# A change to a kernel

A Trainium2 kernel in raw Bass. Each change is traced through the code before it is run; then its result is given, and at the end why.

## The inputs

From the reference program:

~~~python
kernel_name = 'mk_conv_seq_d2_conv_nchw512_r4_c5bf84'
~~~

The reference program's inputs, by name, type and shape:

~~~text
x: float32 [8, 128, 32, 32]
L0_conv_ln1_g: float32 [128]
L0_conv_ln1_b: float32 [128]
L0_conv_in_w: float32 [384, 128]
L0_conv_in_b: float32 [384]
L0_conv_out_w: float32 [128, 128]
L0_conv_out_b: float32 [128]
L0_conv_ln2_g: float32 [128]
L0_conv_ln2_b: float32 [128]
L0_conv_fc1_w: float32 [256, 128]
L0_conv_fc1_b: float32 [256]
L0_conv_fc2_w: float32 [128, 256]
L0_conv_fc2_b: float32 [128]
L1_conv_wq: float32 [64, 128]
L1_conv_bq: float32 [64]
L1_conv_wk: float32 [64, 128]
L1_conv_bk: float32 [64]
L1_conv_wv: float32 [64, 128]
L1_conv_bv: float32 [64]
L1_conv_wo: float32 [128, 64]
L1_conv_bo: float32 [128]
~~~

## The kernel

This version passes the check below. Parts that the changes do not touch are left out, as marked.

~~~python
from contextlib import ExitStack
import concourse.bass as bass
from concourse import mybir
F32 = mybir.dt.float32
F32R = mybir.dt.float32r
BF16 = mybir.dt.bfloat16
ACT = mybir.ActivationFunctionType
ALU = mybir.AluOpType
AXIS_X = mybir.AxisListType.X
IMAGES, C, SIDE = 8, 128, 32
WIN = 8
KEYS = WIN * WIN
TOKENS = SIDE * SIDE
HALF = TOKENS // 2
WH = HALF // KEYS
PAIRS = WH // 2
HEADS, DH = 8, 16
QUADS = 4
HIDDEN = 256
E = 64
EPS = 1e-5
SCORE_SCALE = DH ** -0.5
VB = DH + 1
# ... lines 24 to 33 left out
    def half(self, c):
        return Half(self, c)
# ... lines 36 to 41 left out
        self.loop, self.c, self.par = loop, c, c % 2
# ... lines 43 to 48 left out
def build(nc, x, ln1_g, ln1_b, in_w, in_b, out_w, out_b, ln2_g, ln2_b, fc1_w, fc1_b, fc2_w, fc2_b,
          wq, bq, wk, bk, wv, bv, wo, bo, out):
    ctx = ExitStack()
    with ctx:
        def sb(name, shape, dt=F32):
            return ctx.enter_context(nc.sbuf_tensor(name, shape, dt))
        def sem(name):
            return ctx.enter_context(nc.semaphore(name))
        def sems(name, n):
            return [sem(f"{name}{k}") for k in range(n)]
        in_w_rows = sb("in_w_rows", [128, 3, C])
        out_w_rows = sb("out_w_rows", [128, C])
        fc1_rows = sb("fc1_rows", [128, 2, C])
        fc2_rows = sb("fc2_rows", [128, HIDDEN])
        kv_rows = sb("kv_rows", [2 * E, C])
        wo_rows = sb("wo_rows", [C, E])
        wq_rows = sb("wq_rows", [E, C])
        cols = sb("cols", [128, 16])
        G1, B1, G2, B2, INB, OUTB, FC1B, FC2B, BO, BQ = 0, 1, 2, 3, 4, 7, 8, 10, 11, 12
        kv_bias = sb("kv_bias", [128, 2 * E])
        wT = sb("wT", [128, 10, C])
        w_full = sb("w_full", [128, 7, C])
        wh = sb("wh", [128, 7, C], F32R)
        wl = sb("wl", [128, 7, C], F32R)
        wv_cols = sb("wv_cols", [128, C])
        qkv_b = sb("qkv_b", [128, 3])
        fc1_b2 = sb("fc1_b2", [128, 2])
        out_b2 = sb("out_b2", [128, 1])
        head_a = sb("head_a", [128, 2])
# ... lines 78 to 84 stand in the diff
        mv1 = sb("mv1", [128, 4, 2])
        rstd1 = sb("rstd1", [128, 4])
        xn_tok = sb("xn_tok", [128, 4, C])
        xn = sb("xn", [C, HALF])
        xn_h = sb("xn_h", [C, HALF], F32R)
        xn_l = sb("xn_l", [C, HALF], F32R)
        q_h = sb("q_h", [C, HALF], F32R)
        q_l = sb("q_l", [C, HALF], F32R)
        k_h = sb("k_h", [C, HALF], F32R)
        k_l = sb("k_l", [C, HALF], F32R)
        v_tok = sb("v_tok", [128, PAIRS, C])
        qd_h = sb("qd_h", [C, 2, QUADS, HALF], F32R)
        qd_l = sb("qd_l", [C, 2, QUADS, HALF], F32R)
        kd_h = sb("kd_h", [C, 2, WH, 2, KEYS], F32R)
        kd_l = sb("kd_l", [C, 2, WH, 2, KEYS], F32R)
        vd = sb("vd", [128, 2, WH, 2, VB, QUADS])
        row_max = sb("row_max", [128, 2, HEADS])
        max_wide = sb("max_wide", [128, 2, HEADS, KEYS], BF16)
        probs = sb("probs", [128, 2, 2, QUADS, KEYS])
# ... lines 104 to 118 left out
        y2_h = sb("y2_h", [C, 2, HALF], F32R)
        y2_l = sb("y2_l", [C, 2, HALF], F32R)
        kv_tok = sb("kv_tok", [128, 2, 4, 2 * E])
        kvT = sb("kvT", [E, E])
        bT = sb("bT", [E, C])
        mT = sb("mT", [C, C])
        m_h = sb("m_h", [C, C], F32R)
        m_l = sb("m_l", [C, C], F32R)
        d_col = sb("d_col", [C, 1])
        out_sb = sb("out_sb", [C, 2, HALF])
        def bank(name, dt=F32):
            return ctx.enter_context(nc.psum_tensor(name, [128, 512], dt))
        p_score = bank("p_score")
        p_scoreT = bank("p_scoreT")
        p_attn = bank("p_attn")
# ... lines 134 to 144 stand in the diff
            sem("xT_ready"), sem("ln1_stats"), sem("ln1_mv"), sem("ln1_var"), sem("ln1_rstd"), sem("xn_tok_set"))
        xnT_ready, xn_high, xn_low, xn_full = sem("xnT_ready"), sem("xn_high"), sem("xn_low"), sem("xn_full")
        q_ready, q_high, q_low, k_ready, k_high, k_low = (
            sem("q_ready"), sem("q_high"), sem("q_low"), sem("k_ready"), sem("k_high"), sem("k_low"))
        v_ready, v_kept = sem("v_ready"), sem("v_kept")
        q_high_dma, q_low_dma, v_dma = sem("q_high_dma"), sem("q_low_dma"), sem("v_dma")
        kd_high, kd_ready = sems("kd_high", 2), sem("kd_ready")
        score_ready, max_ready, max_wide_ready = sems("score_ready", 4), sems("max_ready", 4), sems("max_wide_ready", 4)
        scoreT_ready, probs_ready = sems("scoreT_ready", 4), sems("probs_ready", 4)
        attn_ready, inv_ready, o_tok_ready = sems("attn_ready", 4), sems("inv_ready", 4), sems("o_tok_ready", 4)
        oT_ready, o_high, o_low, proj_ready, y1_ready = (
            sem("oT_ready"), sem("o_high"), sem("o_low"), sem("proj_ready"), sem("y1_ready"))
        yT_ready, ln2_stats, ln2_mv, ln2_var, ln2_rstd, yn_tok_set = (
            sem("yT_ready"), sem("ln2_stats"), sem("ln2_mv"), sem("ln2_var"), sem("ln2_rstd"), sem("yn_tok_set"))
        ynT_ready, yn_high, yn_low = sem("ynT_ready"), sem("yn_high"), sem("yn_low")
        fc1_ready, hid_high, hid_full, hid_low = sems("fc1_ready", 2), sems("hid_high", 2), sems("hid_full", 2), sems("hid_low", 2)
        fc2_ready, y2_ready, y2_high, y2_low = sem("fc2_ready"), sem("y2_ready"), sem("y2_high"), sem("y2_low")
        kv_ready, kv_kept = sem("kv_ready"), sem("kv_kept")
        kvT_ready, kvT_kept, bT_ready, bT_kept = sem("kvT_ready"), sem("kvT_kept"), sem("bT_ready"), sem("bT_kept")
        mT_ready, mT_kept, m_high, m_low, d_kept = sem("mT_ready"), sem("mT_kept"), sem("m_high"), sem("m_low"), sem("d_kept")
        fin_ready, fin_kept = sems("fin_ready", 2), sems("fin_kept", 2)
# ... lines 166 to 172 stand in the diff
            return half.rearrange("p (v win row c) -> p v win row c", v=2, win=4, row=WIN)[:, v]
        def in_rows(half, v):
            return half.rearrange("p (v row win c) -> p v win row c", v=2, row=WIN, win=4)[:, v]
        def images(eng, prologue, step_even, step_odd, epilogue):
            prologue(Loop(eng, 0))
            first, last = Loop(eng, 0), Loop(eng, IMAGES - 1)
            step_even(first, more=True, c=False)
            step_odd(first, more=True, d=False)
            with eng.Fori(1, IMAGES - 1) as i:
                body = Loop(eng, i)
                step_even(body, more=True, c=True)
                step_odd(body, more=True, d=True)
            step_even(last, more=False, c=True)
            step_odd(last, more=False, d=True)
            epilogue(last)
# ... lines 188 to 195 stand in the diff
            def load_x(h):
                src = x_rows[h.loop.number(1, h.c // 2), h.par]
                if h.follows(2):
                    sp.wait_ge(xT_ready, h.n(2))
                if h.follows(2):
                    sp.wait_ge(x_res_set, h.n(2))
# ... lines 202 to 208 stand in the diff
            load(kv_rows[0:E, :], wk)
            load(kv_rows[E:2 * E, :], wv)
# ... lines 211 to 221 stand in the diff
            def spread_q(h):
                sp.wait_ge(q_high, h.n())
                if h.follows(2):
                    sp.wait_ge(scoreT_ready[PAIRS - 1], h.n(2))
                for j in range(QUADS):
                    head_pair = slice(32 * j, 32 * j + 32)
                    sp.dma_start(qd_h[head_pair, h.par, j, :].bitcast(F32), q_h[head_pair, :].bitcast(F32)).then_inc(q_high_dma, 16)
                sp.wait_ge(q_low, h.n())
                for j in range(QUADS):
                    head_pair = slice(32 * j, 32 * j + 32)
                    sp.dma_start(qd_l[head_pair, h.par, j, :].bitcast(F32), q_l[head_pair, :].bitcast(F32)).then_inc(q_low_dma, 16)
            def spread_v(h):
                sp.wait_ge(v_kept, h.n())
                if h.follows(2):
                    sp.wait_ge(attn_ready[PAIRS - 1], h.n(2))
                slot = vd[:, h.par].rearrange("row (p win) a d j -> row p win a (d j)", win=2)
                for a in range(2):
                    for win in range(2):
                        sp.dma_start(slot[64 * a:64 * a + 64, :, win, a, 0:KEYS],
                                     v_tok[64 * win:64 * win + 64, :, 64 * a:64 * a + 64]).then_inc(v_dma, 16)
            def store(loop, c):
                for half in range(2):
                    dst = out.rearrange("b c (h row) win -> b h c (row win)", h=2)[loop.number(1, c), half]
# ... lines 245 to 254 stand in the diff
                spread_q(loop.half(1))
                spread_v(loop.half(1))
            def step_odd(loop, more, d):
                if more:
                    load_x(loop.half(3))
                    spread_q(loop.half(2))
                    spread_v(loop.half(2))
                if d:
                    store(loop, -1)
            def epilogue(loop):
                store(loop, 0)
                for half in range(2):
                    sp.wait_ge(out_dma[half], 16 * IMAGES)
            images(sp, prologue, step_even, step_odd, epilogue)
        @block.gpsimd
        def _(pool):
            pool.memset(ident[:], 0.0).then_inc(ident_set, 1)
            pool.wait_ge(ident_set, 1)
            pool.affine_select(out=ident[:], in_=ident[:], compare_op=ALU.not_equal, fill=1.0, base=0,
                               pattern=[[-1, 128]], channel_multiplier=1).then_inc(ident_set, 1)
# ... lines 275 to 280 stand in the diff
                pool.wait_ge(x_dma[h.par], h.of_parity(times=16))
                if h.follows(2):
                    pool.wait_ge(y1_ready, h.n(2))
                waited()
                for v in range(2):
                    last = pool.tensor_scalar(in_windows(x_res[:, h.par, :], v), in_rows(x_in[:, h.par, :], v),
                                              out_b2[:, 0:1], None, ALU.add)
                last.then_inc(x_res_set, 1)
            def rstd(h, mv, mv_set, var_set, out_, out_set, read):
                pool.wait_ge(mv_set, h.n())
                if h.follows(1):
                    pool.wait_ge(read, h.n(1))
                waited()
                pool.tensor_scalar(out_[:], mv[:, :, 1], EPS, None, ALU.add).then_inc(var_set, 1)
                pool.wait_ge(var_set, h.n())
                pool.tensor_tensor(out_[:], out_[:], minus_half[:], ALU.pow).then_inc(out_set, 1)
            def hidden_low(h, t):
                pool.wait_ge(hid_high[t], h.n())
                pool.wait_ge(hid_full[t], h.n())
                if h.follows(1):
                    pool.wait_ge(fc2_ready, h.n(1))
                pool.tensor_tensor(hid_l[:, t], hid[:, t], hid_h[:, t].bitcast(F32), ALU.subtract).then_inc(hid_low[t], 1)
            def y2_low_part(h):
                pool.wait_ge(y2_high, h.n())
                pool.tensor_tensor(y2_l[:, h.par], y2[:], y2_h[:, h.par].bitcast(F32), ALU.subtract).then_inc(y2_low, 1)
            def rstd1_of(h):
                rstd(h, mv1, ln1_mv, ln1_var, rstd1, ln1_rstd, xn_tok_set)
            def rstd2_of(h):
# ... lines 309 to 317 stand in the diff
                    y2_low_part(tail)
                if with_c:
                    rstd2_of(c)
                if with_a:
                    residual(a)
                if with_next:
                    rstd1_of(next_a)
                if with_c:
                    hidden_low(c, 0)
                    hidden_low(c, 1)
            def step_even(loop, more, c):
                step(loop, loop.half(0), True, more, c, c)
            def step_odd(loop, more, d):
                step(loop, loop.half(1), more, more, True, d)
            def epilogue(loop):
                c = loop.half(1)
                y2_low_part(loop.half(0))
                rstd2_of(c)
                hidden_low(c, 0)
                hidden_low(c, 1)
                y2_low_part(c)
            images(pool, prologue, step_even, step_odd, epilogue)
        @block.tensor
        def _(pe):
            def three_passes(dst, blocks, moving):
                passes = [(weight, moving_part) for (b_h, b_l), (m_h, m_l) in zip(blocks, moving)
                          for weight, moving_part in ((b_h, m_h), (b_h, m_l), (b_l, m_h))]
                for k, (weight, moving_part) in enumerate(passes):
                    last = pe.matmul(dst, weight, moving_part, start=k == 0, stop=k == len(passes) - 1)
# ... lines 347 to 367 stand in the diff
                    pe.wait_ge(v_kept, h.n(1))
                for t in range(4):
                    last = pe.transpose(p_a[0][:, C * t:C * t + C], x_in[:, h.par, C * t:C * t + C], ident[:])
                last.then_inc(xT_ready, 1)
            def a_back(h):
                pe.wait_ge(xn_tok_set, h.n())
                if h.follows(1):
                    pe.wait_ge(k_high, h.n(1))
                if h.follows(1):
                    pe.wait_ge(k_low, h.n(1))
                for t in range(4):
                    last = pe.transpose(p_a[1][:, C * t:C * t + C], xn_tok[:, t, :], ident[:])
                last.then_inc(xnT_ready, 1)
            def a_q(h):
# ... lines 382 to 387 left out
            def a_v(h):
                pe.wait_ge(q_high, h.n())
                pe.wait_ge(q_low, h.n())
                for p in range(PAIRS):
                    last = pe.matmul(p_a[0][:, C * p:C * p + C], xn[:, C * p:C * p + C], wv_cols[:],
                                     start=True, stop=True)
                last.then_inc(v_ready, 1)
            def b_score(h, p):
                if p == 0:
                    pe.wait_ge(q_high_dma, h.n(times=16 * QUADS))
# ... lines 398 to 403 left out
                for j in range(QUADS):
                    for win, rows in ((1, 2 * KEYS), (0, KEYS)):
                        last = pe.matmul(p_score[0:rows, 2 * KEYS * j:2 * KEYS * (j + 1)],
                                         qd_h[:, h.par, j, 2 * KEYS * p:2 * KEYS * p + rows],
                                         kd_h[:, h.par, 2 * p + win], start=True, stop=True)
                last.then_inc(score_ready[p], 1)
            def b_scoreT(h, p):
                pe.wait_ge(max_wide_ready[p], h.n())
                if p == 0:
                    pe.wait_ge(q_low_dma, h.n(times=16 * QUADS))
# ... lines 414 to 418 left out
                dst = p_scoreT[:].rearrange("row (win j q) -> row win j q", win=2, j=QUADS)
                for j in range(QUADS):
                    pe.matmul(dst[:, :, j, :], max_wide[:, p % 2, 2 * j:2 * j + 2, :],
                              neg_ident[:], start=j == 0, stop=False, skip_group_check=True)
                for win in range(2):
                    window = 2 * p + win
                    for k, (kd, qd) in enumerate(((kd_h, qd_h), (kd_h, qd_l), (kd_l, qd_h))):
                        last = pe.matmul(dst[:, win], kd[:, h.par, window], qd[:, h.par, :, KEYS * window:KEYS * (window + 1)],
                                         start=False, stop=win == 1 and k == 2, skip_group_check=True)
                last.then_inc(scoreT_ready[p], 1)
            def b_attn(h, p):
# ... lines 430 to 436 left out
                for win in range(2):
                    for j in range(QUADS):
                        last = pe.matmul(p_attn[64 * win:64 * win + 64, 2 * VB * j:2 * VB * (j + 1)],
                                         probs[:, p % 2, win, j, :],
                                         vd[:, h.par, 2 * p + win, :, :, j].rearrange("row a d -> row (a d)"),
                                         start=True, stop=True)
                last.then_inc(attn_ready[p], 1)
            def c_transpose(h):
# ... lines 445 to 449 left out
                for p in range(PAIRS):
                    last = pe.transpose(p_c[0][:, C * p:C * p + C], o_tok[:, p, :], ident[:])
                last.then_inc(oT_ready, 1)
            def c_project(h):
                pe.wait_ge(o_high, h.n())
                pe.wait_ge(o_low, h.n())
                three_passes(p_c[0][:], [weights(O_)], [(o_h[:], o_l[:])]).then_inc(proj_ready, 1)
            def c_yT(h):
                pe.wait_ge(y1_ready, h.n())
                for t in range(4):
                    last = pe.transpose(p_c[0][:, C * t:C * t + C], y1[:, h.par, C * t:C * t + C], ident[:])
                last.then_inc(yT_ready, 1)
            def c_back(h):
                pe.wait_ge(yn_tok_set, h.n())
                for t in range(4):
                    last = pe.transpose(p_c[0][:, C * t:C * t + C], yn_tok[:, t, :], ident[:])
                last.then_inc(ynT_ready, 1)
            def c_fc1(h, t):
# ... lines 468 to 472 left out
                three_passes(p_c[t][:], [weights(F1_ + t)], [(yn_h[:], yn_l[:])]).then_inc(fc1_ready[t], 1)
            def c_fc2(h):
# ... lines 475 to 478 left out
                three_passes(p_c[1][:], [weights(F2_), weights(F2_ + 1)],
                             [(hid_h[:, t], hid_l[:, t]) for t in range(2)]).then_inc(fc2_ready, 1)
            def c_kv(h):
                pe.wait_ge(y2_ready, h.n())
                for t in range(4):
                    last = pe.matmul(p_c[1][:, C * t:C * t + C], y2[:, C * t:C * t + C], wT[:, 8, :],
                                     start=True, stop=True)
                last.then_inc(kv_ready, 1)
            def d_kvT(loop, c):
# ... lines 488 to 490 left out
                for n in range(8):
                    tile = kv_tok[:, n // 4, n % 4]
                    last = pe.matmul(p_d[0:E, 0:E], tile[:, E:2 * E], tile[:, 0:E], start=n == 0, stop=n == 7)
                last.then_inc(kvT_ready, 1)
            def d_bT(loop, c):
                pe.wait_ge(kvT_kept, loop.image(c))
                pe.sem_inc(pe_waits, 1)
                pe.matmul(p_d[0:E, 0:C], kvT[:], wT[0:E, 9, :], start=True, stop=True).then_inc(bT_ready, 1)
            def d_mT(loop, c):
                pe.wait_ge(bT_kept, loop.image(c))
                pe.matmul(p_d[:, 0:C], wq_rows[:], bT[:], start=True, stop=True)
                pe.matmul(p_d[:, C:C + 1], bT[:], col(BQ, rows=E), start=True, stop=True).then_inc(mT_ready, 1)
            def d_final(loop, c, half):
                if half == 0:
                    pe.wait_ge(m_high, loop.image(c))
                    pe.wait_ge(m_low, loop.image(c))
                    pe.wait_ge(d_kept, loop.image(c))
                    pe.wait_ge(y2_low, loop.number(2, 2 * c + 2))
                else:
                    pe.wait_ge(fin_kept[0], loop.image(c))
                three_passes(p_d[:], [(m_h[:], m_l[:])], [(y2_h[:, half], y2_l[:, half])]).then_inc(fin_ready[half], 1)
            def prologue(loop):
# ... lines 513 to 525 stand in the diff
                if with_c:
                    c_transpose(c)
                if with_a:
                    a_back(a)
                b_score(b, 1)
                b_scoreT(b, 0)
                if with_c:
                    c_project(c)
                b_score(b, 2)
                if with_tail:
                    c_fc2(tail)
                b_attn(b, 0)
                if with_c:
                    c_yT(c)
                if with_a:
# ... lines 541 to 555 left out
                if with_d:
                    d_mT(loop, -1)
                if with_next:
                    a_transpose(next_a)
                if with_c:
                    c_back(c)
                b_attn(b, 2)
                if with_d:
                    d_final(loop, -1, 0)
                b_scoreT(b, 3)
                if with_c:
                    c_fc1(c, 0)
                    c_fc1(c, 1)
                if with_d:
                    d_final(loop, -1, 1)
# ... lines 571 to 576 stand in the diff
                c = loop.half(1)
                c_fc2(loop.half(0))
                c_transpose(c)
                c_kv(loop.half(0))
                c_project(c)
                c_yT(c)
                c_back(c)
                c_fc1(c, 0)
                c_fc1(c, 1)
                c_fc2(c)
                c_kv(c)
                d_kvT(loop, 0)
                d_bT(loop, 0)
                d_mT(loop, 0)
                d_final(loop, 0, 0)
# ... lines 592 to 594 left out
        def _(act):
            def load_exp_table(h):
                if h.follows(1):
                    act.wait_ge(exp_table, h.n(1))
                act.activation(table_sink[:, 0:1], ident[:, 0:1], ACT.Exp).then_inc(exp_table, 1)
            def load_silu_table(h):
                if h.follows(1):
                    act.wait_ge(silu_table, h.n(1))
                act.activation(table_sink[:, 1:2], ident[:, 0:1], ACT.Silu).then_inc(silu_table, 1)
            def a_xn(h):
# ... lines 605 to 609 left out
                for dst, done in ((xn_h, xn_high), (xn, xn_full)):
                    for v in range(2):
                        last = act.activation(in_windows(dst[:], v), in_rows(p_a[1][:], v), ACT.Copy)
                    last.then_inc(done, 1)
            def a_q(h):
                act.wait_ge(q_ready, h.n())
                if h.follows(1):
                    act.wait_ge(q_high_dma, h.n(1, times=16 * QUADS))
                act.activation(q_h[:], p_a[0][:], ACT.Identity, bias=qkv_b[:, 0:1]).then_inc(q_high, 1)
            def a_k(h):
# ... lines 620 to 624 left out
                act.activation(k_h[:], p_a[1][:], ACT.Identity, bias=qkv_b[:, 1:2]).then_inc(k_high, 1)
# ... lines 626 to 636 left out
            def b_exp(h, p):
# ... lines 638 to 643 left out
                act.activation(probs[:, p % 2], p_scoreT[:].rearrange("row (win j q) -> row win j q", win=2, j=QUADS),
                               ACT.Exp, scale=SCORE_SCALE).then_inc(probs_ready[p], 1)
# ... lines 646 to 655 left out
            def c_o(h):
# ... lines 657 to 659 left out
                act.activation(o_h[:], p_c[0][:], ACT.Copy).then_inc(o_high, 1)
            def c_yn(h):
# ... lines 662 to 664 left out
                act.activation(yn_h[:], p_c[0][:], ACT.Copy).then_inc(yn_high, 1)
            def c_silu(h, t):
                act.wait_ge(fc1_ready[t], h.n())
                if h.follows(1):
                    act.wait_ge(fc2_ready, h.n(1))
                if h.follows(1):
                    act.wait_ge(hid_low[t], h.n(1))
                act.activation(hid_h[:, t], p_c[t][:], ACT.Silu, bias=fc1_b2[:, t:t + 1]).then_inc(hid_high[t], 1)
                act.activation(hid[:, t], p_c[t][:], ACT.Silu, bias=fc1_b2[:, t:t + 1]).then_inc(hid_full[t], 1)
            def d_out(loop, c, half):
                act.wait_ge(fin_ready[half], loop.image(c))
                if loop.follows(c - 1):
                    act.wait_ge(out_dma[half], loop.image(c - 1, times=16))
                for v in range(2):
                    last = act.activation(in_rows(out_sb[:, half, :], v), in_windows(p_d[:], v), ACT.Identity,
                                          bias=d_col[:, 0:1])
                last.then_inc(fin_kept[half], 1)
# ... lines 682 to 687 stand in the diff
                a_q(a)
                a_k(a)
                a_k_block(a, 0)
                a_k_block(a, 1)
                a_v(a)
            def step(loop, b, with_a, with_next, with_c, with_tail, with_d):
                a, next_a, c, tail = loop.half(b.c + 1), loop.half(b.c + 2), loop.half(b.c - 1), loop.half(b.c - 2)
                if with_c:
                    c_o(c)
                load_exp_table(b)
                if with_a:
                    a_xn(a)
                b_exp(b, 0)
                b_widen(b, 2)
                if with_tail:
# ... lines 703 to 724 left out
            def step_even(loop, more, c):
                step(loop, loop.half(0), True, more, c, c, False)
            def step_odd(loop, more, d):
                step(loop, loop.half(1), more, more, True, d, d)
            def epilogue(loop):
                c = loop.half(1)
                c_y2(loop.half(0))
                c_o(c)
                c_yn(c)
                c_silu(c, 0)
                c_silu(c, 1)
                c_y2(c)
                d_out(loop, 0, 0)
                d_out(loop, 0, 1)
# ... lines 739 to 777 stand in the diff
                    last = dve.bn_stats(stats[:, t, :], src[:, C * t:C * t + C])
                last.then_inc(stats_set, 1)
                if h.follows(1):
                    dve.wait_ge(read, h.n(1))
                dve.wait_ge(stats_set, h.n())
                dve.sem_inc(dve_waits, 1)
                for t in range(4):
                    last = dve.bn_aggr(mv[:, t, :], stats[:, t, :])
                last.then_inc(mv_set, 1)
            def normalise(h, dst, src, mv, rstd, rstd_set, done, read):
                dve.wait_ge(rstd_set, h.n())
                if h.follows(1):
                    dve.wait_ge(read, h.n(1))
                for t in range(4):
                    last = dve.tensor_scalar(dst[:, t, :], src[:, C * t:C * t + C], mv[:, t, 0:1], rstd[:, t:t + 1],
                                             ALU.subtract, ALU.mult)
                last.then_inc(done, 1)
# ... lines 795 to 798 left out
            def a_xn(h):
# ... lines 800 to 802 left out
                for v in range(2):
                    last = dve.tensor_tensor(in_windows(xn_l[:], v), in_rows(p_a[1][:], v),
                                             in_windows(xn_h[:].bitcast(F32), v), ALU.subtract)
                last.then_inc(xn_low, 1)
            def a_q(h):
                dve.wait_ge(q_high, h.n())
                if h.follows(1):
                    dve.wait_ge(q_low_dma, h.n(1, times=16 * QUADS))
                dve.scalar_tensor_tensor(q_l[:], p_a[0][:], qkv_b[:, 0:1], q_h[:].bitcast(F32),
                                         ALU.add, ALU.subtract).then_inc(q_low, 1)
            def a_k(h):
# ... lines 814 to 816 left out
                dve.scalar_tensor_tensor(k_l[:], p_a[1][:], qkv_b[:, 1:2], k_h[:].bitcast(F32),
                                         ALU.add, ALU.subtract).then_inc(k_low, 1)
            def a_k_low_blocks(h):
# ... lines 820 to 822 left out
                for a in range(2):
                    last = dve.tensor_scalar(kd_l[:, h.par, :, a, :],
                                             k_l[:].bitcast(F32).rearrange("p (win k) -> p win k", k=KEYS),
                                             head_a[:, a:a + 1], None, ALU.mult)
                last.then_inc(kd_ready, 1)
            def b_max(h, p):
# ... lines 829 to 834 left out
                dve.tensor_reduce(row_max[:, p % 2], p_score[:].rearrange("row (h k) -> row h k", h=HEADS), AXIS_X, ALU.max
# ... lines 836 to 842 left out
            def b_norm(h, p):
# ... lines 844 to 847 left out
                heads = p_attn[:, 0:HEADS * VB].rearrange("row (h d) -> row h d", h=HEADS)
                dve.reciprocal(inv_sum[:], heads[:, :, DH]).then_inc(inv_ready[p], 1)
                dve.wait_ge(inv_ready[p], h.n())
                dve.tensor_tensor(o_tok[:, p, :].rearrange("row (h d) -> row h d", h=HEADS), heads[:, :, 0:DH],
                                  inv_sum[:].unsqueeze(2).to_broadcast([128, HEADS, DH]), ALU.mult
                                  ).then_inc(o_tok_ready[p], 1)
            def c_o(h):
# ... lines 855 to 857 left out
                dve.tensor_tensor(o_l[:], p_c[0][:], o_h[:].bitcast(F32), ALU.subtract).then_inc(o_low, 1)
            def c_y1(h):
# ... lines 860 to 863 left out
                dve.tensor_tensor(y1[:, h.par], p_c[0][:], x_res[:, h.par, :], ALU.add).then_inc(y1_ready, 1)
            def c_stats(h):
                statistics(h, p_c[0], yT_ready, stats2, ln2_stats, mv2, ln2_mv, yn_tok_set)
            def c_norm(h):
                normalise(h, yn_tok, p_c[0], mv2, rstd2, ln2_rstd, yn_tok_set, ynT_ready)
            def c_yn(h):
                dve.wait_ge(yn_high, h.n())
                dve.tensor_tensor(yn_l[:], p_c[0][:], yn_h[:].bitcast(F32), ALU.subtract).then_inc(yn_low, 1)
            def c_y2(h):
# ... lines 873 to 876 left out
                dve.scalar_tensor_tensor(y2[:], p_c[1][:], col(FC2B), y1[:, h.par], ALU.add, ALU.add).then_inc(y2_ready, 1)
            def c_kv(h):
# ... lines 879 to 881 left out
                dve.tensor_tensor(kv_tok[:, h.par], p_c[1][:].rearrange("row (t e) -> row t e", t=4),
                                  kv_bias[:].unsqueeze(1).to_broadcast([128, 4, 2 * E]), ALU.add).then_inc(kv_kept, 1)
            def d_kvT(loop, c):
                dve.wait_ge(kvT_ready, loop.image(c))
                dve.tensor_scalar(kvT[:], p_d[0:E, 0:E], 1.0 / TOKENS, None, ALU.mult).then_inc(kvT_kept, 1)
            def d_bT(loop, c):
                dve.wait_ge(bT_ready, loop.image(c))
                dve.tensor_copy(bT[:], p_d[0:E, 0:C]).then_inc(bT_kept, 1)
            def d_mT(loop, c):
                dve.wait_ge(mT_ready, loop.image(c))
                if loop.follows(c - 1):
                    dve.wait_ge(fin_ready[1], loop.image(c - 1))
                if loop.follows(c - 1):
                    dve.wait_ge(fin_kept[1], loop.image(c - 1))
                dve.tensor_tensor(mT[:], p_d[:, 0:C], ident[:], ALU.add).then_inc(mT_kept, 1)
                dve.tensor_tensor(d_col[:], p_d[:, C:C + 1], col(BO), ALU.add).then_inc(d_kept, 1)
                dve.wait_ge(mT_kept, loop.image(c))
                dve.tensor_copy(m_h[:], mT[:]).then_inc(m_high, 1)
                dve.wait_ge(m_high, loop.image(c))
                dve.tensor_tensor(m_l[:], mT[:], m_h[:].bitcast(F32), ALU.subtract).then_inc(m_low, 1)
# ... lines 902 to 914 stand in the diff
                b_max(b, 0)
                b_widen_first(b, 0)
                if with_c:
                    c_o(c)
                b_max(b, 1)
                b_widen_first(b, 1)
                if with_c:
                    c_y1(c)
                b_max(b, 2)
                if with_a:
                    a_xn(a)
                if with_tail:
                    c_y2(tail)
                b_norm(b, 0)
# ... lines 929 to 941 left out
                if with_d:
                    d_bT(loop, -1)
                b_norm(b, 1)
                if with_d:
                    d_mT(loop, -1)
                if with_next:
                    a_stats(next_a)
                if with_c:
                    c_yn(c)
                b_norm(b, 2)
                if with_a:
                    a_k_low_blocks(a)
                if with_next:
                    a_norm(next_a)
# ... lines 956 to 961 stand in the diff
                c = loop.half(1)
                c_y2(loop.half(0))
                c_o(c)
                c_kv(loop.half(0))
                c_y1(c)
                c_stats(c)
                c_norm(c)
                c_yn(c)
                c_y2(c)
                c_kv(c)
                d_kvT(loop, 0)
                d_bT(loop, 0)
                d_mT(loop, 0)
            images(dve, prologue, step_even, step_odd, epilogue)
# ... lines 976 to 992 left out
~~~

## The check

Each version is built for the chip and then run in the instruction-level simulator with its race detector on. The run must end, and the outputs must be finite and agree with the reference within bounds. A version can fail by a data race, a semaphore race, a deadlock, NaN or inf, wrong values, a read of memory that it has not written, or a refusal by the build. The simulator fills memory that was never written with NaN and refuses most reads of bytes that still belong to an earlier tile.

## Change 1, to the kernel above

~~~diff
--- before.py
+++ after.py
@@ -78,7 +78,7 @@
         ident = sb("ident", [128, 128])
         neg_ident = sb("neg_ident", [128, 128], BF16)
         minus_half = sb("minus_half", [128, 4])
-        table_sink = sb("table_sink", [128, 2])
+        table_sink = sb("table_sink", [128, 3])
         x_in = sb("x_in", [C, 2, HALF])
         x_res = sb("x_res", [C, 2, HALF])
         stats1 = sb("stats1", [128, 4, 6])
@@ -134,11 +134,11 @@
         p_a = [bank("p_a0"), bank("p_a1")]
         p_c = [bank("p_c0"), bank("p_c1")]
         p_d = bank("p_d")
-        w_dma = sem("w_dma")
-        const_set, ident_set, const_ready = sem("const_set"), sem("ident_set"), sem("const_ready")
+        qkv_w_dma, w_dma = sem("qkv_w_dma"), sem("w_dma")
+        ident_set, const_ready = sem("ident_set"), sem("const_ready")
+        q_zero_set, v_const_set = sems("q_zero_set", 2), sem("v_const_set")
         wT_ready, wT_kept, bias_ready, bias_kept = sem("wT_ready"), sem("wT_kept"), sem("bias_ready"), sem("bias_kept")
-        ob_ready, ob_kept, w_scaled, w_high, w_ready = (
-            sem("ob_ready"), sem("ob_kept"), sem("w_scaled"), sem("w_high"), sem("w_ready"))
+        ob_kept, w_scaled, w_high, w_ready = sem("ob_kept"), sem("w_scaled"), sem("w_high"), sem("w_ready")
         x_dma = sems("x_dma", 2)
         x_res_set = sem("x_res_set")
         xT_ready, ln1_stats, ln1_mv, ln1_var, ln1_rstd, xn_tok_set = (
@@ -166,7 +166,7 @@
         out_dma = sems("out_dma", 2)
         exp_table, silu_table = sem("exp_table"), sem("silu_table")
         pool_waits, pe_waits, dve_waits = sem("pool_waits"), sem("pe_waits"), sem("dve_waits")
-        W_LOADS = 20
+        QKV_W_LOADS, W_LOADS = 4, 16
         def col(k, n=1, rows=128):
             return cols[0:rows, k:k + n]
         def in_windows(half, v):
@@ -188,8 +188,8 @@
         block = ctx.enter_context(nc.Block())
         @block.sync
         def _(sp):
-            def load(dst, src):
-                sp.dma_start(dst, src).then_inc(w_dma, 16)
+            def load(dst, src, done=w_dma):
+                sp.dma_start(dst, src).then_inc(done, 16)
             def column(v, n=1):
                 return v.rearrange("(n p) -> p n", n=n)
             x_rows = x.rearrange("b c (h row) win -> b h c (row win)", h=2)
@@ -202,7 +202,12 @@
                 sp.dma_start(x_in[:, h.par, :], src).then_inc(x_dma[h.par], 16)
             first = Loop(sp, 0)
             load_x(first.half(0))
-            load(in_w_rows[:], in_w.rearrange("(n p) c -> p n c", n=3))
+            load(in_w_rows[:], in_w.rearrange("(n p) c -> p n c", n=3), qkv_w_dma)
+            with nc.allow_non_contiguous_dma(reason="biases and gains, one element per partition"):
+                load(col(B1), column(ln1_b), qkv_w_dma)
+                load(col(G1), column(ln1_g), qkv_w_dma)
+                load(col(INB, 3), column(in_b, 3), qkv_w_dma)
+            load_x(first.half(1))
             load(out_w_rows[:], out_w)
             load(fc1_rows[:], fc1_w.rearrange("(n p) c -> p n c", n=2))
             load(fc2_rows[:], fc2_w)
@@ -211,11 +216,9 @@
             load(wo_rows[:], wo)
             load(wq_rows[:], wq)
             with nc.allow_non_contiguous_dma(reason="biases and gains, one element per partition"):
-                load(col(INB, 3), column(in_b, 3))
-                load(col(FC1B, 2), column(fc1_b, 2))
-                for k, v in ((G1, ln1_g), (B1, ln1_b), (G2, ln2_g), (B2, ln2_b), (OUTB, out_b),
-                             (FC2B, fc2_b), (BO, bo)):
-                    load(col(k), column(v))
+                for k, v, n in ((OUTB, out_b, 1), (G2, ln2_g, 1), (B2, ln2_b, 1), (FC1B, fc1_b, 2), (FC2B, fc2_b, 1),
+                                (BO, bo, 1)):
+                    load(col(k, n), column(v, n))
                 load(col(BQ, rows=E), column(bq))
             load(kv_bias[:, 0:E], bass.AP(bk.tensor, 0, [[0, 128], [1, E]]))
             load(kv_bias[:, E:2 * E], bass.AP(bv.tensor, 0, [[0, 128], [1, E]]))
@@ -245,10 +248,11 @@
                     sp.wait_ge(fin_kept[half], loop.image(c))
                     sp.dma_start(dst, out_sb[:, half, :]).then_inc(out_dma[half], 16)
             def prologue(loop):
-                sp.wait_ge(const_set, 7)
+                sp.wait_ge(q_zero_set[0], 2)
                 spread_q(loop.half(0))
+                sp.wait_ge(v_const_set, 5)
                 spread_v(loop.half(0))
-                load_x(loop.half(1))
+                sp.wait_ge(q_zero_set[1], 2)
             def step_even(loop, more, c):
                 if more:
                     load_x(loop.half(2))
@@ -275,6 +279,12 @@
             pool.wait_ge(ident_set, 2)
             pool.tensor_scalar(neg_ident[:], ident[:], -1.0, None, ALU.mult).then_inc(const_ready, 1)
             pool.memset(minus_half[:], -0.5).then_inc(const_ready, 1)
+            pool.memset(vd[:], 0.0).then_inc(v_const_set, 1)
+            pool.wait_ge(v_const_set, 1)
+            for a in range(2):
+                for s in range(2):
+                    pool.memset(vd[64 * a:64 * a + 64, s, :, a, DH, :], 1.0).then_inc(v_const_set, 1)
+            pool.wait_ge(v_const_set, 5)
             def waited():
                 pool.sem_inc(pool_waits, 1)
             def residual(h):
@@ -309,9 +319,11 @@
                 rstd(h, mv2, ln2_mv, ln2_var, rstd2, ln2_rstd, yn_tok_set)
             def prologue(loop):
                 rstd1_of(loop.half(0))
+                pool.memset(qd_h[:, 1].bitcast(F32), 0.0).then_inc(q_zero_set[1], 1)
+                pool.memset(qd_l[:, 1].bitcast(F32), 0.0).then_inc(q_zero_set[1], 1)
+                rstd1_of(loop.half(1))
                 pool.wait_ge(ob_kept, 1)
                 residual(loop.half(0))
-                rstd1_of(loop.half(1))
             def step(loop, b, with_a, with_next, with_c, with_tail):
                 a, next_a, c, tail = loop.half(b.c + 1), loop.half(b.c + 2), loop.half(b.c - 1), loop.half(b.c - 2)
                 if with_tail:
@@ -347,21 +359,28 @@
                 return last
             def weights(b):
                 return wh[:, b, :], wl[:, b, :]
+            def load_qkv_weights():
+                pe.wait_ge(qkv_w_dma, 16 * QKV_W_LOADS)
+                for k in range(3):
+                    last = pe.transpose(p_score[:, C * k:C * k + C], in_w_rows[:, k, :], ident[:])
+                last.then_inc(wT_ready, 1)
+                pe.wait_ge(wT_kept, 1)
+                for k in range(3):
+                    last = pe.matmul(p_d[:, k:k + 1], wT[:, k, :], col(B1), start=True, stop=True)
+                last.then_inc(bias_ready, 1)
             def load_weights():
                 pe.wait_ge(w_dma, 16 * W_LOADS)
-                pe.wait_ge(ident_set, 2)
-                blocks = [in_w_rows[:, k, :] for k in range(3)] + [out_w_rows[:]] + \
-                         [fc1_rows[:, k, :] for k in range(2)] + [fc2_rows[:, 0:C], fc2_rows[:, C:2 * C]] + [kv_rows[:]]
-                banks = [p_score, p_scoreT, p_attn]
+                blocks = [out_w_rows[:]] + [fc1_rows[:, k, :] for k in range(2)] + \
+                         [fc2_rows[:, 0:C], fc2_rows[:, C:2 * C]] + [kv_rows[:]]
                 for k, weight in enumerate(blocks):
-                    pe.transpose(banks[k // 4][:, C * (k % 4):C * (k % 4) + C], weight, ident[:])
-                pe.transpose(p_attn[0:E, C:2 * C], wo_rows[:], ident[:]).then_inc(wT_ready, 1)
-                pe.wait_ge(wT_kept, 1)
-                for k, (b, v) in enumerate(((0, B1), (1, B1), (2, B1), (4, B2), (5, B2))):
-                    last = pe.matmul(p_d[:, k:k + 1], wT[:, b, :], col(v), start=True, stop=True)
-                last.then_inc(bias_ready, 1)
+                    pe.transpose(p_c[k // 4][:, C * (k % 4):C * (k % 4) + C], weight, ident[:])
+                pe.transpose(p_c[1][0:E, 2 * C:3 * C], wo_rows[:], ident[:]).then_inc(wT_ready, 1)
+            def load_biases():
+                pe.wait_ge(wT_kept, 2)
                 pe.wait_ge(bias_kept, 1)
-                pe.matmul(p_d[:, 8:9], wT[:, 3, :], qkv_b[:, 2:3], start=True, stop=True).then_inc(ob_ready, 1)
+                for k in range(2):
+                    pe.matmul(p_d[:, 3 + k:4 + k], wT[:, 4 + k, :], col(B2), start=True, stop=True)
+                pe.matmul(p_d[:, 8:9], wT[:, 3, :], qkv_b[:, 2:3], start=True, stop=True).then_inc(bias_ready, 1)
             def a_transpose(h):
                 pe.wait_ge(x_dma[h.par], h.of_parity(times=16))
                 if h.follows(1):
@@ -513,13 +532,16 @@
                 a = loop.half(0)
                 pe.wait_ge(ident_set, 2)
                 a_transpose(a)
-                load_weights()
+                load_qkv_weights()
                 a_back(a)
                 pe.wait_ge(w_ready, 1)
                 a_q(a)
                 a_k(a)
                 a_v(a)
+                load_weights()
                 a_transpose(loop.half(1))
+                load_biases()
+                pe.wait_ge(const_ready, 4)
             def step(loop, b, with_a, with_next, with_c, with_tail, with_d):
                 a, next_a, c, tail = loop.half(b.c + 1), loop.half(b.c + 2), loop.half(b.c - 1), loop.half(b.c - 2)
                 b_score(b, 0)
@@ -571,6 +593,8 @@
                 b_attn(b, 3)
             def step_even(loop, more, c):
                 step(loop, loop.half(0), True, more, c, c, False)
+                if not c:
+                    pe.wait_ge(w_ready, 2)
             def step_odd(loop, more, d):
                 step(loop, loop.half(1), more, more, True, d, d)
             def epilogue(loop):
@@ -682,6 +706,7 @@
             def prologue(loop):
                 a = loop.half(0)
                 act.wait_ge(ident_set, 2)
+                act.activation(table_sink[:, 2:3], ident[:, 0:1], ACT.Exp)
                 act.wait_ge(const_ready, 4)
                 act.wait_ge(bias_kept, 1)
                 a_xn(a)
@@ -739,39 +764,44 @@
             images(act, prologue, step_even, step_odd, epilogue)
         @block.vector
         def _(dve):
-            dve.memset(qd_h[:].bitcast(F32), 0.0).then_inc(const_set, 1)
-            dve.memset(qd_l[:].bitcast(F32), 0.0).then_inc(const_set, 1)
-            dve.memset(vd[:], 0.0).then_inc(const_set, 1)
-            dve.wait_ge(const_set, 3)
-            for a in range(2):
-                for s in range(2):
-                    dve.memset(vd[64 * a:64 * a + 64, s, :, a, DH, :], 1.0).then_inc(const_set, 1)
+            dve.memset(qd_h[:, 0].bitcast(F32), 0.0).then_inc(q_zero_set[0], 1)
+            dve.memset(qd_l[:, 0].bitcast(F32), 0.0).then_inc(q_zero_set[0], 1)
             dve.wait_ge(ident_set, 2)
             heads = ident[:].rearrange("p (j a d) -> p a j d", j=QUADS, a=2)
             for a in range(2):
                 dve.tensor_reduce(head_a[:, a:a + 1], heads[:, a], mybir.AxisListType.XY, ALU.add).then_inc(const_ready, 1)
-            def load_weights():
+            def load_qkv_weights():
                 dve.wait_ge(wT_ready, 1)
-                dve.tensor_copy(wT[:, 0:4, :], p_score[:])
-                dve.tensor_copy(wT[:, 4:8, :], p_scoreT[:])
-                dve.tensor_copy(wT[0:E, 9, :], p_attn[0:E, C:2 * C])
-                dve.tensor_copy(wT[:, 8, :], p_attn[:, 0:C]).then_inc(wT_kept, 1)
-                dve.wait_ge(bias_ready, 1)
-                dve.tensor_tensor(fc1_b2[:], p_d[:, 3:5], col(FC1B, 2), ALU.add)
-                dve.tensor_tensor(qkv_b[:], p_d[:, 0:3], col(INB, 3), ALU.add).then_inc(bias_kept, 1)
+                dve.tensor_copy(wT[:, 0:3, :], p_score[:, 0:3 * C]).then_inc(wT_kept, 1)
                 dve.wait_ge(wT_kept, 1)
                 dve.tensor_scalar(w_full[:, Q_:K_ + 1, :], wT[:, 0:2, :], col(G1), None, ALU.mult)
+                dve.tensor_scalar(wv_cols[:].rearrange("p (a d j) -> p a d j", a=2, d=DH),
+                                  wT[:, 2, :].rearrange("p (j a d) -> p a d j", j=QUADS, a=2), col(G1), None, ALU.mult
+                                  ).then_inc(w_scaled, 1)
+                dve.wait_ge(w_scaled, 1)
+                dve.tensor_copy(wh[:, 0:2], w_full[:, 0:2]).then_inc(w_high, 1)
+                dve.wait_ge(w_high, 1)
+                dve.tensor_tensor(wl[:, 0:2], w_full[:, 0:2], wh[:, 0:2].bitcast(F32), ALU.subtract).then_inc(w_ready, 1)
+                dve.wait_ge(bias_ready, 1)
+                dve.tensor_tensor(qkv_b[:], p_d[:, 0:3], col(INB, 3), ALU.add).then_inc(bias_kept, 1)
+            def load_weights():
+                dve.wait_ge(wT_ready, 2)
+                dve.tensor_copy(wT[:, 3:7, :], p_c[0][:])
+                dve.tensor_copy(wT[0:E, 9, :], p_c[1][0:E, 2 * C:3 * C])
+                dve.tensor_copy(wT[:, 7:9, :], p_c[1][:, 0:2 * C]).then_inc(wT_kept, 1)
+            def load_biases():
+                dve.wait_ge(bias_ready, 2)
+                dve.tensor_tensor(fc1_b2[:], p_d[:, 3:5], col(FC1B, 2), ALU.add)
+                dve.tensor_tensor(out_b2[:], p_d[:, 8:9], col(OUTB), ALU.add).then_inc(ob_kept, 1)
+            def split_weights():
+                dve.wait_ge(wT_kept, 2)
                 dve.tensor_copy(w_full[:, O_, :], wT[:, 3, :])
                 dve.tensor_scalar(w_full[:, F1_:F1_ + 2, :], wT[:, 4:6, :], col(G2), None, ALU.mult)
-                dve.tensor_scalar(wv_cols[:].rearrange("p (a d j) -> p a d j", a=2, d=DH),
-                                  wT[:, 2, :].rearrange("p (j a d) -> p a d j", j=QUADS, a=2), col(G1), None, ALU.mult)
                 dve.tensor_copy(w_full[:, F2_:F2_ + 2, :], wT[:, 6:8, :]).then_inc(w_scaled, 1)
-                dve.wait_ge(w_scaled, 1)
-                dve.tensor_copy(wh[:], w_full[:]).then_inc(w_high, 1)
-                dve.wait_ge(w_high, 1)
-                dve.tensor_tensor(wl[:], w_full[:], wh[:].bitcast(F32), ALU.subtract).then_inc(w_ready, 1)
-                dve.wait_ge(ob_ready, 1)
-                dve.tensor_tensor(out_b2[:], p_d[:, 8:9], col(OUTB), ALU.add).then_inc(ob_kept, 1)
+                dve.wait_ge(w_scaled, 2)
+                dve.tensor_copy(wh[:, 2:7], w_full[:, 2:7]).then_inc(w_high, 1)
+                dve.wait_ge(w_high, 2)
+                dve.tensor_tensor(wl[:, 2:7], w_full[:, 2:7], wh[:, 2:7].bitcast(F32), ALU.subtract).then_inc(w_ready, 1)
             def statistics(h, src, ready, stats, stats_set, mv, mv_set, read):
                 dve.wait_ge(ready, h.n())
                 for t in range(4):
@@ -902,13 +932,15 @@
             def prologue(loop):
                 a = loop.half(0)
                 a_stats(a)
-                load_weights()
+                load_qkv_weights()
                 a_norm(a)
                 a_xn(a)
                 a_q(a)
                 a_k(a)
                 a_k_low_blocks(a)
+                load_weights()
                 a_stats(loop.half(1))
+                load_biases()
                 a_norm(loop.half(1))
             def step(loop, b, with_a, with_next, with_c, with_tail, with_d):
                 a, next_a, c, tail = loop.half(b.c + 1), loop.half(b.c + 2), loop.half(b.c - 1), loop.half(b.c - 2)
@@ -956,6 +988,8 @@
                 b_norm(b, 3)
             def step_even(loop, more, c):
                 step(loop, loop.half(0), True, more, c, c, False)
+                if not c:
+                    split_weights()
             def step_odd(loop, more, d):
                 step(loop, loop.half(1), more, more, True, d, d)
             def epilogue(loop):
~~~

### Trace

1. The hunks, in order.
 - `table_sink` grows to [128, 3], 4 bytes per partition.
 - Semaphores: `qkv_w_dma`, `q_zero_set[2]` and `v_const_set` are added; `const_set` and `ob_ready` go.
 - `W_LOADS` splits into 4 and 16.
 - SP: `load` takes a semaphore. Loads are reordered, with `load_x(first.half(1))` moved early. The prologue waits change.
 - Pool: `vd` memsets arrive from the vector engine, as do the memsets of `qd_h[:, 1]` and `qd_l[:, 1]`. `rstd1_of(half 1)` moves ahead of `residual(half 0)`.
 - PE: weight loading splits into `load_qkv_weights` (p_score, p_d), `load_weights` (p_c) and `load_biases` (p_d). New waits include `const_ready` 4 and `w_ready` 2.
 - ACT: one extra Exp into `table_sink[:, 2:3]`.
 - DVE: the same split, with `split_weights` after the first even step.

2. DMA counts. On `qkv_w_dma`: in_w, B1, G1, INB make 4, and the wait is 64. On `w_dma`: out_w, fc1, fc2, wk, wv, wo, wq are 7, the loop adds 6, BQ 1, kv_bias 2, giving 16 and a wait of 256. Each wait takes the whole total, so no partial count from mixed transfers can meet it. The Trainium skill (DMA page) says only the full increment of 16 means landed data; both totals satisfy that.

3. Who orders the readers of each column? G1, B1 and INB are read after `pe.wait_ge(qkv_w_dma, ...)`, the vector engine through `wT_ready` 1 and `bias_ready` 1. G2, FC1B, OUTB, FC2B, BO and kv_bias are read by DVE after `dve.wait_ge(wT_ready, 2)`, which follows PE's wait on `w_dma`. B2, BQ and `wq_rows` are read by PE after its own wait. None is read early.

4. Zeros in `qd`. DVE zeroes parity 0 (`q_zero_set[0]` reaches 2), Pool zeroes parity 1 (`q_zero_set[1]` reaches 2). SP waits on the first before `spread_q(half(0))`. Is parity 1 waited before its spread? `spread_q(loop.half(1))` is in `step_even`, after the prologue's last line `sp.wait_ge(q_zero_set[1], 2)`. PE reads the zeros only after `q_high_dma` and `q_low_dma`, which follow SP's wait. Slices 0 and 1 are disjoint bytes. Pool writes SBUF only, so the operand is legal.

5. `vd`. Pool memsets everything, waits for 1, writes four blocks of ones on partitions 0–63 and 64–127, and reaches 5. The wait between the zeroing and the ones respects the skill's warning (GPSIMD page) that consecutive Pool instructions are not a barrier. SP waits for 5 before `spread_v`, which writes `0:KEYS` of (d j), so d stays below 16 and column DH keeps its ones. PE's `b_attn` has its waits left out, but it reads data that `spread_v` writes under `v_dma`; those lines are untouched.

6. Transposes, first part. p_score columns 0..383 take blocks 0..2, DVE copies them to `wT[:, 0:3]`, and `wT_kept` becomes 1. PE waits for it before the three bias matmuls into p_d columns 0..2. p_score is next written by `b_score`, after that wait. `qkv_b` reads p_d after `bias_ready` 1 and signals `bias_kept`. PE next touches p_d in `load_biases`, after `pe.wait_ge(bias_kept, 1)`, so no bank conflict there.

7. Second part. Blocks: out, fc1×2, fc2×2, kv. k = 0..3 go to p_c[0], k = 4, 5 to p_c[1] columns 0 and 128, wo to p_c[1][0:64, 256:384]. DVE copies p_c[0] to slots 3..6, p_c[1][:, 0:256] to 7..8, wo to slot 9. The old layout was 3 = out, 4–5 = fc1, 6–7 = fc2, 8 = kv, 9 = wo, so indices agree. PE waits for `wT_kept` 2 before it can reach any later `p_c` write.

8. Biases. `load_biases` writes p_d columns 3, 4 (fc1) and 8 (out) and signals `bias_ready` 2; DVE reads 3:5 and 8:9. Those are all written. Could a later p_d write by PE collide with that DVE read? The first is in an odd step with `d` true. PE has by then passed `pe.wait_ge(w_ready, 2)`, which DVE raises after `load_biases`. Closed.

9. Weights. Is anything of blocks 2..6 used before `split_weights`? The first even step has c False, so no projection, fc1, fc2 or kv; `a_q` and `a_k` need blocks 0 and 1, ready at `w_ready` 1, and `wv_cols` is written before `w_scaled` 1, which precedes it. After the step PE waits for `w_ready` 2, before the odd step's `c_project`. The splits 0:2 and 2:7 cover all seven, and `w_scaled` and `w_high` climb to 2 with their waits at 2. The exact values of `Q_` to `F2_` are in lines left out; seven slots and the old full-range copy fit Q, K, O, F1×2, F2×2. DVE writes to 2:7 do not overlap PE's reads of 0:2.

10. `fc1_b2` lost its path to ACT through `bias_kept`. ACT first reads it in `c_silu` behind `fc1_ready`, which PE raises after its `w_ready` 2 wait; `w_ready` 2 is a later DVE completion, after self-waits on DVE. `out_b2` reaches Pool by `ob_kept` 1. Both ordered.

11. Constants. `neg_ident` is read by PE in `b_scoreT`; `pe.wait_ge(const_ready, 4)` covers it. `head_a` is read by ACT after its own `const_ready` 4. For DVE's own read of `head_a`, the self-waits in `load_qkv_weights` (`wT_kept`, `w_scaled`, `w_high`) lie between write and read. `minus_half` is followed on Pool by waits on `v_const_set` 5, later completions of the same queue. ident is waited by every reader.

12. Deadlock walk. PE: a_transpose(0), QKV load, a_back, q, k, v, `load_weights`, a_transpose(1), `load_biases`. DVE: a_stats(0), QKV load, a_norm, a_xn, a_q, a_k, low blocks, `load_weights`, a_stats(1), `load_biases`, a_norm(1). Pool: constants, rstd1(0), qd memsets, rstd1(1), residual(0). ACT waits for `bias_kept` 1, raised before a_norm(0). a_transpose(1) needs `v_kept` 1 from ACT's prologue and x_dma[1], issued up front. a_stats(1) needs `xT_ready` 2 and `xn_tok_set` 1. rstd1(1) needs `ln1_mv` 2, and a_norm(1) needs rstd1(1). residual(0) needs `ob_kept`, from `load_biases`, which waits on nothing of Pool's residual. SP's `load_x(half(2))` waits for `x_res_set` 1 and proceeds. The final `w_ready` 2 wait sits after PE issued `b_attn(b, 3)`, so DVE's `b_norm(b, 3)` can finish first. No cycle.

13. Semaphore races. Each twice-used semaphore of the weight loads (`wT_ready`, `wT_kept`, `bias_ready`, `w_scaled`, `w_high`, `w_ready`) has one incrementing engine. The wait for 1 precedes the second increment: PE's wait on `wT_kept` 1 comes before it raises `wT_ready` 2; DVE's `bias_ready` 1 wait comes before `bias_kept`; PE's `w_ready` 1 wait comes before the scores DVE needs to reach `split_weights`. `const_ready` has two sources but is only waited at its total of 4.

14. The ACT Exp reads `ident[:, 0:1]` after `ident_set` 2 and writes a column nobody else uses; e¹ is finite. The early x load goes to `x_in[:, 1]`, untouched before.

15. Weighing: no fault found. The riskiest new access is the delayed write of `wh[:, 2:7]` and `wl[:, 2:7]`, closed by `pe.wait_ge(w_ready, 2)` under the same `if not c`. What remains is the left-out waits. The forecast is a pass.

Verdict before the run: it passes the check (chance of passing: 88 in 100).

### Result

The version passed the check.

## Why change 1 passed

A near version failed with a data race:

~~~text
RaceCondition: Serialization hazard (Pool instruction with Q7 core 0 writing SBUF partitions 64-79 then Pool instruction with Q7 core 4 writing SBUF partitions 64-79): the earlier instruction is Pool instruction #14 and engine Pool is only synchronized with Pool instructions through #10 when the current instruction issues; two Q7 cores both reading, or both writing, the same 16 SBUF partitions at the same time can corrupt data and hang the Pool engine (seen on trn2 hardware). Make the Pool engine wait for the earlier instruction's completion before it issues the current one.
Earlier instruction:
[cut]
~~~

From that version to this one (the hunks that bear on the fault; 9 others are left out):

~~~diff
--- before.py
+++ after.py
@@ -285,4 +285,5 @@
                 for s in range(2):
                     pool.memset(vd[64 * a:64 * a + 64, s, :, a, DH, :], 1.0).then_inc(v_const_set, 1)
+            pool.wait_ge(v_const_set, 5)
             def waited():
                 pool.sem_inc(pool_waits, 1)
~~~

The fragile place is the boundary between Pool's `vd` memsets, which this change brings to Pool, and its next compute instruction. The ones with `a=1` are written through `vd[64 * a:64 * a + 64, ...]`. That operand starts at partition 64, so Q7 core 0 writes partitions 64-79. Operands starting at partition 0 give those partitions to core 4.

Before these memsets, `pool.wait_ge(v_const_set, 1)` separates the full `vd` zeroing. After them, `pool.wait_ge(v_const_set, 5)` separates whatever Pool does next: 1 zeroing plus 4 blocks of ones.

In the hunk printed, the near version lacks only that second wait on Pool; 9 other hunks are not shown. Its message names core 0 and then core 4, both writing 64-79, with Pool synchronized through #10 but not #14. The earlier instruction is likely an `a=1` memset. The later one is cut from the message; it is likely the first `tensor_scalar` of `rstd`, writing all 128 partitions of `rstd1`. If so, the bytes differ, and by the message the shared partitions suffice.

The rule against two cores writing the same 16 partitions comes from the message. The Trainium skill's GPSIMD page supplies the basis, that consecutive Pool instructions are no barrier between cores. In the kernel before the change, the vector engine did these memsets, so no Q7 core was involved.

The trace in hindsight. The forecast was right. Step 5 closed the wait for 1 between the zeroing and the ones, but followed only bytes of `vd` and did not ask which cores the next Pool instruction uses. Step 11 cited the deciding wait, "waits on `v_const_set` 5", for `minus_half` alone. Step 15 ranked the delayed `wh`/`wl` write as riskiest, so the Pool core hazard was never traced. Recounted: 4 and 16 loads give 64 and 256; `v_const_set` ends at 5; `const_ready` at 4. Step 9 rested on unprinted values of `Q_` to `F2_`, and steps 5 and 12 partly on left-out waits. The pass settles these for the checker; a chip execution is not run.

To carry over. When memsets move to Pool and some operands start at partition 64, check that a wait or an explicit drain on Pool covers their completion before its next instruction that starts at partition 0 and writes the same partitions, even if the two write different buffers.
